# A change to a kernel

A Trainium2 kernel in raw Bass. Each change is traced through the code before it is run; then its result is given, and at the end why.

## The inputs

From the reference program:

~~~python
kernel_name = 'mk_gnn_ffn_d1_gnn_r8_d37eb0'
~~~

The reference program's inputs, by name, type and shape:

~~~text
x: float32 [6250, 256]
src: int32 [100000]
dst: int32 [100000]
L0_gnn_W1: float32 [512, 256]
L0_gnn_g1: float32 [512]
L0_gnn_b1: float32 [512]
L0_gnn_W2: float32 [256, 512]
L0_gnn_g2: float32 [256]
L0_gnn_b2: float32 [256]
L0_ffn_W1: float32 [256, 1024]
L0_ffn_b1: float32 [1024]
L0_ffn_Wg: float32 [1024, 8]
L0_ffn_bg: float32 [8]
L0_ffn_Wd: float32 [8, 1024, 256]
L0_ffn_bd: float32 [8, 256]
~~~

## The kernel

This version passes the check below. Parts that the changes do not touch are left out, as marked.

~~~python
from contextlib import ExitStack
import concourse.bass as bass
from concourse import mybir
F32, F16, I32, F32R = mybir.dt.float32, mybir.dt.float16, mybir.dt.int32, mybir.dt.float32r
ACT = mybir.ActivationFunctionType
ALU = mybir.AluOpType
AX = mybir.AxisListType
P = 128
N, C, IC, HID, NEXP, NE = 6250, 256, 512, 1024, 8, 100000
EPS = 1e-5
NT = -(-N // P)
NP_ = NT * P
LAST = N - (NT - 1) * P
KC, KI, KH = C // P, IC // P, HID // P
WIN = 5
# ... lines 16 to 20 left out
NADJ = max(DENSE)
NG = NT - DENSE[0]
NBUILT = NT - NADJ
HALF = 64
WJ = -(-HALF // WIN)
WP = NADJ * P // HALF
# ... lines 27 to 51 left out
def gnn_ffn_kernel(nc, x, src, dst, w1t, g1, b1, w2t, g2, b2, fw1, fb1, fwg, fbg, fwd, fbd, out, upto=99):
    with ExitStack() as ctx:
        m = Names()
        m.sem = lambda name: ctx.enter_context(nc.semaphore(name))
# ... lines 56 to 67 left out
        base = 16512
        def at(name, off, shape, dt):
            return nc.alloc_sbuf_tensor_at(name, shape, dt, offset=base + off)
        R1, R2, R3, R4, R5 = 0, 52224, 102400, 152576, 177664
# ... lines 72 to 77 left out
        m.agg1 = at("agg1", R2, [P, KC, NP_], F32)
        m.agg2 = at("agg2", R1, [P, KC, NP_], F32)
        m.adj = at("adj", R3, [P, 3, P, NT], F16)
        m.grows = at("grows", R3 + 37632, [P, GR, BT, 2 * C], F16)
        m.tmp_g = at("tmp_g", R1 + 50176, [P, 2, C], F32)
# ... lines 83 to 91 stand in the diff
        m.h23 = at("h23", R3, [P, 2, NP_], F32)
        m.end = END
        take = Place(m, R5)
        def small(name, shape, dt):
            return take(name, [P, *shape], dt)
        m.keyrem = small("keyrem", [2, WJ, WP], F32)
        m.gsrc = small("gsrc", [NG, TPG], I32)
# ... lines 99 to 122 left out
        m.alpha = small("alpha", [KH], F32)
# ... lines 124 to 135 left out
        m.src_pad = nc.dram_tensor("src_pad", [EPAD], I32, kind="Internal").ap()
        m.dst_pad = nc.dram_tensor("dst_pad", [EPAD], I32, kind="Internal").ap()
        m.edge_rows = nc.dram_tensor("edge_rows", [NROWS, 2 * P], I32, kind="Internal").ap()
        m.first_dram = nc.dram_tensor("first_dram", [(NT + 1) * P], F32, kind="Internal").ap()
        m.xn_dram = nc.dram_tensor("xn_dram", [NP_, 2 * C], F16, kind="Internal").ap()
        m.w1_dram = nc.dram_tensor("w1_dram", [W1ITEMS, P, 2 * 512], F16, kind="Internal").ap()
        m.wd_dram = nc.dram_tensor("wd_dram", [WDITEMS, P, 2 * 512], F16, kind="Internal").ap()
# ... lines 143 to 149 stand in the diff
        args.x, args.src, args.dst, args.out = x, src, dst, out
        args.w1t, args.g1, args.b1, args.w2t, args.g2, args.b2 = w1t, g1, b1, w2t, g2, b2
        args.fw1, args.fb1, args.fwg, args.fbg, args.fwd, args.fbd = fw1, fb1, fwg, fbg, fwd, fbd
        m.s_align = [m.sem(f"align_{n}") for n in ("dve", "rowi", "edges", "keyw", "keyt")]
# ... lines 154 to 157 left out
        m.agg = aggregate_tensors(m)
# ... lines 159 to 166 left out
        m.gw = gate_weights(m)
# ... lines 168 to 173 left out
class Place:
    def __init__(self, m, start):
        self.m, self.next = m, start
    def __call__(self, name, shape, dt):
        size = mybir.dt.size(dt)
        for n in shape[1:]:
            size *= n
        t = self.m.at(name, self.next, shape, dt)
# ... lines 182 to 187 stand in the diff
        if meanwhile:
            meanwhile(eng)
        eng.wait_ge(t.s_edges, 16 * WJ)
        dstv = t.edges[:, :, P:2 * P]
        srcv = t.edges[:, :, 0:P]
        eng.tensor_tensor(t.dl[:, :, :], dstv, m.w5[:WP, :].unsqueeze(2).to_broadcast([WP, WJ, P]), ALU.subtract).then_inc(t.s_dve, 1)
        eng.tensor_scalar(t.chunk[:, :, :], srcv, 7, None, ALU.arith_shift_right).then_inc(t.s_dve, 1)
        eng.tensor_scalar(t.lowi[:, :, :], srcv, P - 1, None, ALU.bitwise_and).then_inc(t.s_dve, 1)
        eng.wait_ge(t.s_dve, 3)
        eng.scalar_tensor_tensor(t.keyw[:, :, :], t.dl[:, :, :], float(NT), t.chunk[:, :, :], ALU.mult, ALU.add).then_inc(t.s_keyw, 1)
        eng.tensor_copy(t.lowf[:, :, :], t.lowi[:, :, :]).then_inc(t.s_keyw, 1)
        flat = m.keyrem[:, :, :, :].rearrange("e k j p -> e (k j) p")
        for b in range(-(-2 * WJ // 8)):
            n = min(8, 2 * WJ - 8 * b)
            eng.wait_ge(t.s_keyt, b + 1)
            last = eng.tensor_copy(flat[:, 8 * b:8 * b + n, :], m.ps[:, b, 0:n * WP].rearrange("e (k p) -> e k p", p=WP))
        last.then_inc(t.s_dve, 1)
        eng.wait_ge(t.s_dve, 4)
    elif name == "gpsimd":
        eng.wait_ge(t.s_rowi, 1)
        for j in range(WJ):
            eng.indirect_dma_start(t.edges[:, j, :], None, m.edge_rows,
                                   bass.IndirectOffsetOnAxis(ap=t.rowi[:, j:j + 1], axis=0)).then_inc(t.s_edges, 16)
    elif name == "tensor":
        eng.wait_ge(t.s_keyw, 2)
# ... lines 213 to 231 left out
def prepare(nc, m, a):
# ... lines 233 to 249 left out
    cnt, first = take("cnt", [P, NT], F32), take("first", [P, NT], F32)
# ... lines 251 to 262 left out
    S = m.short_sem
    s_x, s_heads, s_pads, s_pad_mem, s_copy, s_rows = S("a_x"), S("a_heads"), S("a_pads"), S("a_pad_mem"), S("a_copy"), S("a_rows")
    s_const, s_headf, s_headp, s_nrow, s_near, s_first, s_firstT = S("a_const"), S("a_headf"), S("a_headp"), S("a_nrow"), m.sem("a_near"), S("a_first"), S("a_firstT")
# ... lines 266 to 268 left out
    s_wm, s_wmT, s_vare, s_rstd, s_par, s_xtail = S("a_wm"), S("a_wmT"), S("a_vare"), S("a_rstd"), S("a_par"), S("a_xtail")
    with nc.Block() as block:
# ... lines 271 to 326 left out
        def _(pool):
# ... lines 328 to 332 left out
            for mat in (m.id32, m.id16):
                pool.affine_select(out=mat[:, :], in_=mat[:, :], compare_op=ALU.not_equal, fill=1.0,
                                   base=0, pattern=[[-1, P]], channel_multiplier=1).then_inc(s_const, 1)
# ... lines 336 to 442 left out
def build_table1(nc, m, a):
    scale, shift = m.at("t1_scale", m.work, [P, NT], F32), m.at("t1_shift", m.work + 224, [P, NT], F32)
    s_scale, s_xs, s_hi, s_lo = m.sem("b_scale"), m.sem("b_xs"), m.sem("b_hi"), m.sem("b_lo")
    groups = table_groups()
    last = len(groups) - 1
    ours = [g for g in range(last) if g % 4 == 3]
    s_xd, s_out = m.sem("b_xd"), m.sem("b_out")
    with nc.Block() as block:
# ... lines 451 to 478 left out
        def _(act):
            def normalise(g):
                t0, k = groups[g]
# ... lines 482 to 498 left out
        self.nd = DENSE[second]
# ... lines 500 to 527 left out
def aggregate_tensors(m):
# ... lines 529 to 536 left out
    a.loc, a.base = take("x_loc", [P, XT], F32), take("x_base", [P, 1], F32)
# ... lines 538 to 541 left out
    a.first, a.sel, a.pick = take("x_first", [P, NT], F32), take("x_sel", [P, NT], F32), take("x_pick", [P, NT], F32)
# ... lines 543 to 546 left out
    S = m.sem
# ... lines 548 to 550 left out
    a.s_kept, a.s_back = [S(f"agg_kept{q}") for q in range(3)], [S(f"agg_back{q}") for q in range(3)]
# ... lines 552 to 558 left out
def convert(m, a, args):
# ... lines 560 to 562 left out
    def kind(n):
# ... lines 564 to 568 left out
    def load(sp, n):
        what, i = kind(n)
        if what == "x":
            if i < XITEMS - 1:
                from_, to = args.x[2 * i * P:2 * (i + 1) * P, :].rearrange("(t p) c -> p t c", p=P), raw(n).rearrange("p (t c) -> p t c", c=C)
            else:
                sp.wait_ge(a.s_zero, 2)
                from_, to = args.x[(NT - 1) * P:N, :], raw(n)[:LAST, 0:C]
        elif what == "w1":
            k, half = divmod(i, 2)
            from_, to = args.fw1[k * P:(k + 1) * P, half * 512:(half + 1) * 512], raw(n)
        else:
            e, k = divmod(i, KH // 2)
            from_, to = args.fwd[e, 2 * k * P:2 * (k + 1) * P, :].rearrange("(t p) c -> p t c", p=P), raw(n).rearrange("p (t c) -> p t c", c=C)
        sp.dma_start(to, from_).then_inc(a.s_raw[n % 2], 16)
    def store(sp, n):
        what, i = kind(n)
        sp.wait_ge(a.s_cvlo, n + 1)
        if what == "x":
            k = min(2, NT - 2 * i)
            to = m.xn_dram[2 * i * P:(2 * i + k) * P, :].rearrange("(t p) c -> p t c", p=P)
            from_ = parts(n)[:, 0:512 * k].rearrange("p (t c) -> p t c", c=512)
        else:
            to, from_ = (m.w1_dram if what == "w1" else m.wd_dram)[i, :, :], parts(n)
        sp.dma_start(to, from_).then_inc(a.s_put[n % 2], 16)
    def high(act, n):
# ... lines 595 to 611 left out
        else:
            k = i % (KH // 2)
            for t in range(2):
                last = act.activation(parts(n)[:, t * C:(t + 1) * C], raw(n)[:, t * C:(t + 1) * C], ACT.Copy,
                                      scale=m.alpha[:, 2 * k + t:2 * k + t + 1])
# ... lines 617 to 635 left out
    def first(dve):
        dve.scalar_tensor_tensor(a.xshift[:, :], m.mean[:, :], -1.0, m.rstd[:, :], ALU.mult, ALU.mult).then_inc(a.s_zero, 1)
    return load, store, high, low, first
def aggregate(nc, m, args, second, table, agg, dis):
    a = m.agg
    p = Plan(second)
    nd, ng, nbat, blk0, bat0, gb0, batches, finished = p.nd, p.ng, p.nbat, p.blk0, p.bat0, p.gb0, p.batches, p.finished
# ... lines 643 to 649 left out
    def again(eng, before, each, after=None):
# ... lines 651 to 693 left out
    def v_main(dve):
        if second:
            cv_first(dve)
        for k in range(nd + 2):
            mine = batches(k - 1)
            groups = groups_of(k - 1) if not second else ()
# ... lines 700 to 730 left out
    def v_again(dve):
        def before():
            def link(ins):
                ins.then_inc(a.x_init, 1)
                before.n += 1
                dve.wait_ge(a.x_init, before.n)
# ... lines 737 to 758 left out
        def each(it):
            def link(ins, n):
                ins.then_inc(a.x_chain, 1)
                dve.wait_ge(a.x_chain, it * CHAIN + n)
# ... lines 763 to 778 left out
            dve.sem_inc(a.x_at, 1)
# ... lines 780 to 788 left out
            dve.sem_inc(a.x_tmp, 1)
# ... lines 790 to 838 left out
    def t_main(pe):
# ... lines 840 to 842 left out
        for i in range(nd + 1):
            if i < nd:
                acc = m.ps[:, 3 + i % 2, :]
# ... lines 846 to 853 stand in the diff
            mine = batches(i)
            groups = groups_of(i) if not second else ()
            for c in range(NT):
                if c % 3 == 0 and c // 3 < len(groups):
                    build_group(pe, groups[c // 3])
# ... lines 859 to 869 left out
    def t_again(pe):
        def each(it):
            pe.wait_ge(a.x_at, it + 1)
            pe.sem_inc(a.x_seen, 1)
# ... lines 874 to 885 left out
    def a_build(act, n):
# ... lines 887 to 890 left out
        half, j, first = window(2 * g)
# ... lines 892 to 894 left out
    def a_dense_lo(act, i):
        b = p.dense[i]
        act.wait_ge(a.s_dense, blk0 + i + 1)
        act.activation(m.tmp_d[:, i % 2, :], m.ps[:, 3 + i % 2, C:2 * C], ACT.Copy, scale=dis[:, b:b + 1]).then_inc(a.s_dhi, 1)
    def a_gather_lo(act, g):
        act.wait_ge(a.s_gused, bat0 + PT * (g + 1))
        act.activation(m.tmp_g[:, g % 2, :], m.ps[:, 5 + g % 2, C:2 * C], ACT.Copy, scale=dis[:, g:g + 1]).then_inc(a.s_ghi, 1)
    def a_out(act, b, at, s_tp, n, s_out):
        act.wait_ge(s_tp, n)
        act.activation(agg[:, :, b * P:(b + 1) * P], m.ps[:, 7, at:at + C].rearrange("p (h d) -> p h d", h=KC),
                       ACT.Copy).then_inc(s_out, 1)
    def a_main(act):
        for k in range(nd + 2):
            groups = groups_of(k - 1) if not second else ()
# ... lines 909 to 937 left out
    def p_again(pool):
        def each(it):
            pool.wait_ge(a.x_idx, it * 32 + 32)
            pool.sem_inc(a.x_seen, 1)
            for j in range(XT):
                pool.indirect_dma_start(m.xrows[:, j, :], None, m.table_dram,
                                        bass.IndirectOffsetOnAxis(ap=a.src[:, j:j + 1], axis=0)).then_inc(a.x_gat, 16)
        again(pool, lambda: None, each)
# ... lines 946 to 955 stand in the diff
                for n in items(k - 2):
                    cv_store(sp, n)
                    if n + 2 < NITEM:
# ... lines 959 to 961 left out
        else:
            for q in range(NADJ):
                sp.wait_ge(a.s_loop, q + 1)
                sp.dma_start(m.adj_dram[ORDER[q] - NBUILT, :, :, :], m.adj[:, q % 3, :, :]).then_inc(a.s_kept[q % 3], 16)
            for q in range(3):
                sp.wait_ge(a.s_kept[q], 16 * len(range(q, NADJ, 3)))
    def s_again(sp):
        def each(it):
            sp.wait_ge(a.x_at, it + 1)
            sp.sem_inc(a.x_seen, 1)
            at = sp.value_load(a.at_i[0:1, 0:1], min_val=0, max_val=NE)
            for to, pad in ((a.src, m.src_pad), (a.dst, m.dst_pad)):
                sp.dma_start(to[:, :], pad[bass.ds(at, XT * P)].rearrange("(p j) -> p j", j=XT)).then_inc(a.x_idx, 16)
# ... lines 975 to 995 left out
def f32r_halves(dve, act, raw, hi, lo, s_in, n_in, s_hi, n_hi, s_lo):
    if act is not None:
        act.wait_ge(s_in, n_in)
        act.activation(hi, raw, ACT.Copy).then_inc(s_hi, 1)
    if dve is not None:
        dve.wait_ge(s_hi, n_hi)
        dve.tensor_tensor(lo, raw, hi.bitcast(F32), ALU.subtract).then_inc(s_lo, 1)
def linear1(nc, m, a):
# ... lines 1004 to 1007 left out
    S = m.middle_sem
# ... lines 1009 to 1039 left out
            def step(s, par, n):
                if n is None or n + 1 < NSB:
                    low(s + 1, 1 - par)
                if n is None or n >= 1:
                    stats(s - 1)
# ... lines 1045 to 1058 left out
            def step(s, par, n):
                if n is None or n + 1 < NSB:
                    high(s + 1, 1 - par)
                if n is None or n >= 1:
                    evacuate(s - 1, 1 - par)
# ... lines 1064 to 1070 left out
            def step(s, par, n):
                pe.wait_ge(s_ulo, s + 1)
                for q in range(2):
                    pe.wait_ge(s_h, 2 * s + (q + 1))
                    for f in (2 * q, 2 * q + 1):
                        for n, (w, u) in enumerate(((w_hi, u_hi), (w_lo, u_hi), (w_hi, u_lo))):
                            for k in range(KC):
                                last = pe.matmul(m.ps[:, 4 * par + f, 0:SB], w[:, k, f * P:(f + 1) * P], u[:, par, k, :],
                                                 start=n == 0 and k == 0, stop=n == 2 and k == KC - 1)
                    last.then_inc(s_mm, 1)
            walk(pe, step)
def chain_on(m, dve):
    def link(ins):
        m.chained += 1
        ins.then_inc(m.s_chain, 1)
        dve.wait_ge(m.s_chain, m.chained)
    return link
def norm1(nc, m, a):
# ... lines 1089 to 1097 left out
    S = m.middle_sem
    s_raw, s_whi, s_wlo, s_ve, s_mh, s_rs = S("e_raw"), S("e_whi"), S("e_wlo"), S("e_ve"), S("e_mh"), S("e_rs")
    s_b, s_bp, s_top, s_topT, s_sc, s_scB = S("e_b"), S("e_bp"), S("e_top"), S("e_topT"), S("e_sc"), S("e_scB")
    with nc.Block() as block:
# ... lines 1102 to 1126 left out
        def _(dve):
# ... lines 1128 to 1136 left out
            dve.scalar_tensor_tensor(bnd[:, :], bnd[:, :], float(N) ** 0.5 + 1.0, babs[:, :], ALU.mult, ALU.add).then_inc(s_b, 1)
# ... lines 1138 to 1143 left out
            dve.tensor_scalar(one[:, 3:4].bitcast(I32), one[:, 2:3].bitcast(I32), 0x7F800000, None, ALU.bitwise_and).then_inc(s_sc, 1)
# ... lines 1145 to 1152 left out
def linear2(nc, m, a):
# ... lines 1154 to 1156 left out
    S = m.middle_sem
# ... lines 1158 to 1162 left out
    s_out = S("f_out")
    h_of = (m.h01, m.h23)
    def walk(step):
        def run(eng):
            for n in range(4):
                step(eng, n, n, n // 2, n)
            with eng.Fori(1, NT // 4 - 1) as k:
                for q in range(4):
                    step(eng, 4 * k + q, q, 2 * k + q // 2, None)
            for n in range(NT // 4 * 4 - 4, NT):
                step(eng, n, n % 4, n // 2, n)
        return run
    with nc.Block() as block:
        @block.sync
        def _(sp):
# ... lines 1178 to 1183 stand in the diff
            dve.sem_inc(s_tlo, 4)
            def split(i, par, pair):
                cols = bass.ds(i * P, P)
                dve.wait_ge(s_r, pair + 1)
# ... lines 1188 to 1196 left out
            def low(i, bank):
                dve.wait_ge(s_thi, i + 1)
                dve.scalar_tensor_tensor(m.table2[:, bass.ds(i, 1), C:].rearrange("p a c -> p (a c)"), m.ps[:, bank, 0:C],
                                         m.dis2[:, bass.ds(i, 1)], m.table2[:, bass.ds(i, 1), :C].rearrange("p a c -> p (a c)"),
                                         ALU.mult, ALU.subtract).then_inc(s_tlo, 1)
            def step(dve, i, q, pair, n):
                if n is None or n + 1 < NT:
                    split(i + 1, (q + 1) % 2, pair + q % 2)
                if n is None or n >= 1:
                    low(i - 1, (q - 1) % 4)
# ... lines 1207 to 1210 left out
        def _(act):
# ... lines 1212 to 1216 left out
            def high(i, bank):
                act.wait_ge(s_mm, i + (1 + 2))
                act.activation(m.table2[:, bass.ds(i, 1), :C].rearrange("p a c -> p (a c)"), m.ps[:, bank, 0:C], ACT.Copy,
                               scale=m.dis2[:, bass.ds(i, 1)]).then_inc(s_thi, 1)
            def step(act, i, q, pair, n):
                if q % 2 == 0 and (n is None or n + 2 < NT):
                    relu(pair + 1, 2 * P if n is None or n + 3 < NT else P)
                if n is None or n >= 1:
                    high(i - 1, (q - 1) % 4)
# ... lines 1226 to 1229 left out
        def _(pe):
            pe.sem_inc(s_mm, 2)
            def step(pe, i, q, pair, n):
                pe.wait_ge(s_split, i + 1)
                pe.wait_ge(s_tlo, i + 1)
                for k, (h, w) in enumerate(((h_hi, m.w2_hi), (h_hi, m.w2_lo), (h_lo, m.w2_hi))):
                    for f in range(KI):
                        last = pe.matmul(m.ps[:, q, 0:C], h[:, q % 2, f, :], w[:, f, :],
                                         start=k == 0 and f == 0, stop=k == 2 and f == KI - 1)
                last.then_inc(s_mm, 1)
            walk(step)(pe)
def finish_gnn(nc, m, a):
    RT, GT = 12, 4
    RG = RT // GT
    xr = m.at("x_ring", m.ring_at, [P, RT, C], F32)
    xnr = m.at("xn_ring", m.ring_at + RT * C * 4, [P, RT, 2 * C], F16)
    take = Place(m, m.work)
    mv2 = take("mv2", [P, KC, 2], F32)
    e2, ve2, mh, rs2 = take("e2", [P, 1], F32), take("ve2", [P, KC], F32), take("mh2", [P, NT], F32), take("rs2", [P, KC], F32)
    a2, b2, tmp = take("a2", [P, KC], F32), take("b2c", [P, KC], F32), take("tmp2", [P, KC], F32)
    st3, mv3 = take("st3", [P, NT, 6], F32), take("mv3", [P, NT, 2], F32)
    ve3, rs3, shift3 = take("ve3", [P, NT], F32), take("rs3", [P, NT], F32), take("shift3", [P, NT], F32)
# ... lines 1252 to 1258 stand in the diff
    gw = m.gw
    with nc.Block() as block:
        @block.sync
        def _(sp):
            def load(q):
                t0, k = groups[q]
                at = t0 % RT
                if t0 + k < NT:
                    sp.dma_start(xr[:, at:at + k, :], a.x[t0 * P:(t0 + k) * P, :].rearrange("(t p) c -> p t c", p=P)).then_inc(s_in[q % RG], 16)
# ... lines 1268 to 1291 stand in the diff
            pool.memset(mh[:, :], -0.5).then_inc(s_mh, 1)
            pool.wait_ge(s_mh, 1)
            pool.wait_ge(s_ve, 1)
            pool.tensor_tensor(rs2[:, :], ve2[:, :], mh[:, :KC], ALU.pow).then_inc(s_rs, 1)
            for q, (t0, k) in enumerate(groups):
                t = slice(t0, t0 + k)
                pool.wait_ge(s_ve3, q + 1)
                pool.tensor_tensor(rs3[:, t], ve3[:, t], mh[:, t], ALU.pow).then_inc(s_rs3, 1)
        @block.vector
        def _(dve):
# ... lines 1302 to 1305 left out
            link(last)
            dve.scalar_tensor_tensor(ve2[:, :], e2[:, 0:1].to_broadcast([P, KC]), EPS, mv2[:, :, 1], ALU.mult, ALU.add).then_inc(s_ve, 1)
            dve.wait_ge(s_rs, 1)
# ... lines 1309 to 1318 stand in the diff
                at = t0 % RT
                dve.wait_ge(s_in[q % RG], 32 * (q // RG + 1))
                dve.wait_ge(s_h, g + 1)
                dve.scalar_tensor_tensor(m.rows[:, t0:t0 + k, 0:C], m.ps[:, g % 4, 0:k * C].rearrange("p (t c) -> p t c", c=C), 0.0,
                                         xr[:, at:at + k, :], ALU.max, ALU.add).then_inc(s_x1, 1)
            def stats(g):
                t0, k = pairs[g]
                q = t0 // GT
                dve.wait_ge(s_x1, g + 1)
                for i in range(t0, t0 + k):
                    dve.bn_stats(st3[:, i, :], m.rows[:, i, 0:C]).then_inc(s_sum, 1)
                if t0 + k == sum(groups[q]):
                    first, n = groups[q]
                    t = slice(first, first + n)
                    dve.wait_ge(s_sum, first + n)
# ... lines 1334 to 1336 left out
                    dve.tensor_scalar(ve3[:, t], mv3[:, t, 1], XSCALE ** -2, EPS * XSCALE ** -2, ALU.mult, ALU.add).then_inc(s_ve3, 1)
            def shifts(q):
                first, n = groups[q]
                t = slice(first, first + n)
                dve.wait_ge(s_rs3, q + 1)
                dve.scalar_tensor_tensor(shift3[:, t], mv3[:, t, 0], -1.0, rs3[:, t], ALU.mult, ALU.mult).then_inc(s_shift3, 1)
            for g in range(len(pairs) + 1):
                if g < len(pairs):
                    residual(g)
                if g >= 1:
                    stats(g - 1)
                if g >= 4 and g % 2 == 0:
# ... lines 1349 to 1354 stand in the diff
                t0, k = groups[q]
                for h in range(KC):
                    v = m.agg2[:, h, t0 * P:(t0 + k) * P]
                    last = act.activation(v, v, ACT.Identity, bias=b2[:, h:h + 1], scale=a2[:, h:h + 1])
                last.then_inc(s_v, 1)
# ... lines 1360 to 1366 stand in the diff
            AHEAD = 4
            for q in range(AHEAD):
                affine(q)
            for q in range(len(groups)):
                normalise(q)
                if q + AHEAD < len(groups):
                    affine(q + AHEAD)
        @block.tensor
        def _(pe):
            for g, (t0, k) in enumerate(pairs):
                q = t0 // GT
                if t0 % GT == 0:
                    pe.wait_ge(s_in[q % RG], 32 * (q // RG + 1))
# ... lines 1380 to 1390 left out
            pe.wait_ge(s_wg, 1)
def ffn_scales(m, a):
# ... lines 1393 to 1400 left out
    S = m.sem
# ... lines 1402 to 1404 left out
    def on_sync(nc, sp):
# ... lines 1406 to 1408 left out
        sp.dma_start(wg_abs[:, :, :], a.fwg.rearrange("(k p) e -> p k e", p=P)).then_inc(s_b1, 16)
    def on_scalar(act):
        def load(k):
            act.dma_start(wd_raw[:, k % 2, :, :], a.fwd[:, k * P:(k + 1) * P, :].rearrange("e p c -> p e c")).then_inc(s_wdp[k % 2], 16)
# ... lines 1413 to 1432 left out
        link = chain_on(m, dve)
# ... lines 1434 to 1466 left out
def ffn(nc, m, a):
    m.wd = m.at("wd", m.wd_at, [P, NEXP, KH // 2, 2, 2, C], F16)
    take = Place(m, m.ff_at + 8192)
    m.xt_hi, m.xt_lo = take("xt_hi", [P, 2, KC, 2 * P], F16), take("xt_lo", [P, 2, KC, 2 * P], F16)
    m.hf = take("hf", [P, KH, 2 * P], F32)
    m.h_hi, m.h_lo = take("h16_hi", [P, 2, KH, 2 * P], F16), take("h16_lo", [P, 2, KH, 2 * P], F16)
    assert take.next <= m.ring_at
    m.hidden = hidden_semaphores(m, "hid")
# ... lines 1475 to 1481 stand in the diff
    u.first = 0
    u.tr = m.sem(f"{tag}_tr")
    u.xthi = m.sem(f"{tag}_xthi")
# ... lines 1485 to 1492 left out
def pe_ahead(pe, u):
    pe.sem_inc(u.up, 2 * KH)
    pe.sem_inc(u.done, 2)
def dve_ahead(dve, u):
    dve.sem_inc(u.xt, 1)
    dve.sem_inc(u.split, KH)
def pe_transpose(pe, m, u, i, rows, ntile):
    pe.wait_ge(u.xt, i + (u.first + 1))
# ... lines 1501 to 1524 left out
def act_hidden(act, m, u, i, par, ntile, nxt):
    n = ntile * P
    i = i + u.first
    def high(h):
        if h in DVE_HIGH:
            return
        act.wait_ge(u.gelu, i * KH + (h + 1 + UB))
        act.activation(m.h_hi[:, par, h, 0:n], m.hf[:, h, 0:n], ACT.Copy, scale=m.beta[:, h:h + 1]).then_inc(u.hi, 1)
    for h in range(KH):
        act.wait_ge(u.up, i * KH + (h + 1 + 2 * KH))
        act.wait_ge(u.split, i * KH + (h + 1))
        act.activation(m.hf[:, h, 0:n], m.ps[:, h % UB, 0:n], ACT.Gelu, bias=m.b1f[:, h:h + 1],
                       scale=m.unscale[:, 0:1]).then_inc(u.gelu, 1)
        if h == 0:
            act.wait_ge(u.done, i + 1)
        else:
            high(h - 1)
        if h == 3 and nxt:
            act_xt(act, m, u, i + 1 - u.first, 1 - par, nxt)
    high(KH - 1)
def dve_xt(dve, m, u, i, par, ntile):
    i = i + u.first
    dve.wait_ge(u.xthi, i + 1)
    dve.tensor_tensor(m.xt_lo[:, par, :, 0:ntile * P],
                      m.ps[:, TBANK, :].rearrange("p (k n) -> p k n", k=KC)[:, :, 0:ntile * P],
                      m.xt_hi[:, par, :, 0:ntile * P], ALU.subtract).then_inc(u.xt, 1)
def dve_hidden(dve, m, u, i, par, ntile, nxt, between={}):
# ... lines 1552 to 1554 left out
    for h in range(KH):
        if h in DVE_HIGH:
            dve.wait_ge(u.gelu, i * KH + (h + 1 + UB))
            dve.tensor_scalar(m.h_hi[:, par, h, 0:n], m.hf[:, h, 0:n], m.beta[:, h:h + 1], None, ALU.mult).then_inc(u.own, 1)
            dve.wait_ge(u.own, i * len(DVE_HIGH) + (DVE_HIGH.index(h) + 1))
        else:
            highs += 1
            dve.wait_ge(u.hi, i * (KH - len(DVE_HIGH)) + highs)
        dve.scalar_tensor_tensor(m.h_lo[:, par, h, 0:n], m.hf[:, h, 0:n], m.beta[:, h:h + 1], m.h_hi[:, par, h, 0:n],
                                 ALU.mult, ALU.subtract).then_inc(u.split, 1)
        if h == 3 and nxt:
            dve_xt(dve, m, u, i + 1 - u.first, 1 - par, nxt)
        if h in between:
            between[h]()
# ... lines 1569 to 1575 stand in the diff
    g.wg_raw, g.wg = take("wg_raw", [P, KH, NEXP], F32), take("wg", [P, KH, 2 * NEXP], F16)
    g.bg = take("bgB", [P, NEXP], F32)
    g.next = take.next
    g.s_w1, g.s_par = m.sem("i_w1"), m.sem("i_par")
    return g
def gate(nc, m, a):
    rows = m.rows
    wg, bg = m.gw.wg, m.gw.bg
# ... lines 1584 to 1592 left out
    padi, prow = take("padi", [1, NEXP], I32), take("prow", [P, RW], F32)
# ... lines 1594 to 1602 left out
    S = m.sem
# ... lines 1604 to 1610 left out
    NPAIR = NT // 2
    LB, RB = (5, 7), 6
    tiles = lambda i: 1 if i == NPAIR else 2
    def steps(eng, step):
        for i in range(4):
            step(eng, i, i % 2, i)
        with eng.Fori(2, NPAIR // 2 - 1) as k:
            step(eng, 2 * k, 0, None)
            step(eng, 2 * k + 1, 1, None)
        for i in range(NPAIR - 2, NPAIR + 1):
            step(eng, i, i % 2, i)
    with nc.Block() as block:
        @block.sync
        def _(sp):
# ... lines 1625 to 1628 left out
            sp.dma_start(m.bd[:, :, :].rearrange("p e c -> p (e c)"), bass.AP(a.fbd.tensor, 0, [[0, P], [1, NEXP * C]])).then_inc(m.s_bd, 16)
            sp.wait_ge(s_const, 8)
            sp.dma_start(m.sorted_rows[NEXP * REG:NEXP * REG + P, :], prow[:, :]).then_inc(s_padded, 16)
            sp.wait_ge(s_pads, 1)
            for e in range(NEXP):
                at = sp.value_load(padi[0:1, e:e + 1], min_val=e * REG, max_val=e * REG + NP_)
                sp.dma_start(m.sorted_rows[bass.ds(at, P), :], prow[:, :]).then_inc(s_padded, 16)
            sp.wait_ge(s_probS, 1)
            sp.dma_start(m.prob_dram.rearrange("(t p) c -> t (p c)", p=P), probT[:, :]).then_inc(m.s_prob, 16)
# ... lines 1638 to 1644 stand in the diff
            pool.wait_ge(s_init, 3)
            pool.affine_select(out=tri[:, :], in_=tri[:, :], compare_op=ALU.is_ge, fill=0.0,
# ... lines 1647 to 1653 stand in the diff
            pool.iota(tv[:, :], [[1, 64]], base=0, channel_multiplier=0, allow_small_or_imprecise_dtypes=True).then_inc(s_const, 1)
            pool.wait_ge(s_const, 8)
            LATE = 6
            for i in range(NPAIR + 1 + LATE):
                if i <= NPAIR:
# ... lines 1659 to 1661 left out
                    pool.tensor_copy(stage[:, i % 2, 0:n, :], rows[:, 2 * i:2 * i + n, 0:C]).then_inc(s_stage, 1)
                if i >= LATE:
                    pool.wait_ge(s_slot, i - LATE + 1)
                    for t in range(2 * (i - LATE), 2 * (i - LATE) + tiles(i - LATE)):
                        n = P if t < NT - 1 else LAST
                        pool.indirect_dma_start(m.sorted_rows, bass.IndirectOffsetOnAxis(ap=slot[:n, t:t + 1], axis=0),
                                                rows[:n, t, :], None).then_inc(s_scat, 16)
            pool.wait_ge(s_scat, 16 * NT)
        @block.tensor
        def _(pe):
            pe_ahead(pe, u)
            pe.wait_ge(s_const, 8)
# ... lines 1674 to 1696 left out
            def step(pe, i, par, n):
                nxt = 0 if n == NPAIR else 1 if n == NPAIR - 1 else 2
                between = {}
                if nxt:
                    between[1] = lambda: transpose(i + 1, 1 - par, nxt)
                if n is None or n >= 3:
                    between[4] = lambda: ranks(pe, i - 3, 1 - par, 2, n)
                pe_hidden(pe, m, u, i, par, 1 if n == NPAIR else 2, between)
                if n is None or n >= 1:
                    logits(pe, i - 1, 1 - par, 2)
# ... lines 1707 to 1714 left out
        def _(act):
            act.sem_inc(u.gelu, UB)
            act_xt(act, m, u, 0, 0, 2)
            def step(act, i, par, n):
                nxt = 0 if n == NPAIR else 1 if n == NPAIR - 1 else 2
                act_hidden(act, m, u, i, par, 1 if n == NPAIR else 2, nxt)
            steps(act, step)
            act.wait_ge(s_oh, NPAIR + 1)
            act.activation(lg[:, 0:NT, :], lg[:, 0:NT, :], ACT.Exp).then_inc(s_ex, 1)
        @block.vector
        def _(dve):
            link = chain_on(m, dve)
            dve_ahead(dve, u)
            dve.sem_inc(s_lgfree, 2)
            link(dve.memset(ones16[:, :], 1.0))
            dve.wait_ge(s_const, 8)
            def choose(dve, i, par, ntile):
# ... lines 1732 to 1742 left out
                dve.sem_inc(s_lgfree, 1)
# ... lines 1744 to 1750 left out
            def place(dve, i, par, ntile):
# ... lines 1752 to 1761 left out
                dve.tensor_copy(slot[:, bass.ds(2 * i, ntile)], slotf[:, t]).then_inc(s_slot, 1)
            def step(dve, i, par, n):
                nxt = 0 if n == NPAIR else 1 if n == NPAIR - 1 else 2
                between = {}
                if n is None or n >= 4:
                    between[0] = lambda: place(dve, i - 4, par, 2)
                if n is None or n >= 2:
                    between[3] = lambda: choose(dve, i - 2, par, 2)
                dve_hidden(dve, m, u, i, par, 1 if n == NPAIR else 2, nxt, between)
# ... lines 1771 to 1801 left out
            dve.reciprocal(m.probs[:, :], m.probs[:, :]).then_inc(s_prob, 1)
            dve.wait_ge(s_probT, 1)
            dve.tensor_copy(probT[:, :], m.ps[:NT, 3, 0:P]).then_inc(s_probS, 1)
def experts(nc, m, a):
    RB4 = 4
    take = Place(m, m.rows_at)
    r = take("in_rows", [P, RB4, 2, RW], F32)
    x1t, outt = take("x1_rows", [P, 2, 2, C], F32), take("out_rows", [P, 2, 2, C], F32)
# ... lines 1810 to 1812 left out
    assert take.next <= m.ff_at
    u = m.hidden
    u.first = -(-NT // 2)
    S = m.sem
# ... lines 1817 to 1822 stand in the diff
    with nc.Block() as block:
        @block.sync
        def _(sp):
            def load(i, q):
                for j in range(2):
                    at = sp.value_load(m.tile_row[0:1, bass.ds(2 * i + j, 1)], min_val=0, max_val=NEXP * REG)
                    sp.dma_start(r[:, q, j, :], m.sorted_rows[bass.ds(at, P), :]).then_inc(s_row[q], 16)
            for i in range(RB4):
                load(i, i)
            with sp.Fori(1, NPAIR // RB4) as k:
                for q in range(RB4):
                    sp.wait_ge(s_used, k * RB4 + (q + 1 - RB4))
                    load(k * RB4 + q, q)
        @block.gpsimd
        def _(pool):
            pool.wait_ge(m.s_prob, 16)
            for i in range(NPAIR + 1):
                par, q = i % 2, i % RB4
                if i >= 2:
                    pool.wait_ge(s_st[par], 32 * (i // 2))
                    pool.sem_inc(s_used, 1)
# ... lines 1844 to 1856 stand in the diff
        @block.tensor
        def _(pe):
            def transpose(i, par, q, uses):
                pe.wait_ge(s_row[q], uses)
                pe_transpose(pe, m, u, i, lambda j, k: r[:, q, j, k * P:(k + 1) * P], 2)
            def down(pe, i, par):
                for j in range(2):
                    e = pe.value_load(m.tile_exp[0:1, bass.ds(2 * i + j, 1)], min_val=0, max_val=NEXP - 1)
                    if j == 0:
                        pe.wait_ge(u.split, KH * i + KH * (u.first + 2))
# ... lines 1867 to 1874 left out
            def step(i, q, k):
                par = q % 2
                pe_hidden(pe, m, u, i, par, 2, {1: lambda: transpose(i + 1, 1 - par, (q + 1) % RB4, k * 32 + 32 * (1 + (q + 1) // RB4))})
                down(pe, i - 1, 1 - par)
# ... lines 1879 to 1881 left out
            with pe.Fori(0, (NPAIR - 2) // RB4) as k:
                for q in range(1, RB4 + 1):
                    step(k * RB4 + q, q, k)
            last = (NPAIR - 2) // RB4
            for q in range(1, NPAIR - 1 - last * RB4):
                step(last * RB4 + q, q, last)
# ... lines 1888 to 1911 stand in the diff
                for j in range(2):
                    dve.wait_ge(s_y, 2 * i + (j + 3))
                    last = dve.scalar_tensor_tensor(outt[:, par, j, :], y[:, par, j, :], pr[:, par, j, :], x1t[:, par, j, :], ALU.mult, ALU.add)
                last.then_inc(s_out, 1)
            dve_xt(dve, m, u, 0, 0, 2)
            dve_hidden(dve, m, u, 0, 0, 2, 2)
            with dve.Fori(0, (NPAIR - 2) // 2) as k:
# ... lines 1919 to 1946 left out
~~~

## The check

Each version is built for the chip and then run in the instruction-level simulator with its race detector on. The run must end, and the outputs must be finite and agree with the reference within bounds. A version can fail by a data race, a semaphore race, a deadlock, NaN or inf, wrong values, a read of memory that it has not written, or a refusal by the build. The simulator fills memory that was never written with NaN and refuses most reads of bytes that still belong to an earlier tile. The race detector takes semaphore waits and drains, with what follows from them, as order. Queue order serves between TensorE's matmuls and transposes, except in the row-tile case below; on another engine it does not order a compute instruction's write after an earlier compute instruction's read, whatever the distance. It also counts as data races, when nothing orders them, two engines on one PSUM bank and 32-partition quadrant, reads included; two matmuls from different row tiles of one tiling mode into one bank and quadrant; and two Pool instructions in which different Q7 cores both read or both write the same 16 partitions, the cores being counted from each operand's start partition. A wait on an engine's compute instruction covers its earlier compute instructions. Most reads of SBUF or PSUM bytes last written under another tensor's name are refused, padding included.

## Change 1, to the kernel above

~~~diff
--- before.py
+++ after.py
@@ -83,9 +83,9 @@
         m.xrows = at("xrows", R3 + 37632, [P, XT, 2 * C], F16)
         m.oh_x = at("oh_x", R3 + 54016, [P, XT, P], F16)
         m.wd_at, m.rows_at = R1, R1 + 4 * NEXP * KH * C
-        m.ff_at = m.rows_at + 50400
+        m.ff_at = m.rows_at + 50784
         m.ring_at = m.ff_at + 36864
-        assert m.ring_at + 24576 <= R5
+        assert m.ring_at + 24576 <= R5 + 2 * WJ * WP * 4
         m.rows = at("rows", m.rows_at, [P, NT, RW], F32)
         m.w1 = at("fw1_parts", m.ff_at, [P, W1ITEMS, 2, 512], F16)
         m.h01 = at("h01", R1, [P, 2, NP_], F32)
@@ -143,7 +143,6 @@
         m.table_dram = nc.dram_tensor("table_dram", [NP_, 2 * C], F16, kind="Internal").ap()
         m.adj_dram = nc.dram_tensor("adj_dram", [NADJ, P, P, NT], F16, kind="Internal").ap()
         m.sorted_rows = nc.dram_tensor("sorted_rows", [(NEXP + 1) * REG, RW], F32, kind="Internal").ap()
-        m.x1_dram = nc.dram_tensor("x1_dram", [NP_, C], F32, kind="Internal").ap()
         m.prob_dram = nc.dram_tensor("prob_dram", [NP_, 1], F32, kind="Internal").ap()
         m.s_chain, m.chained = m.sem("chain"), 0
         args = Names()
@@ -182,6 +181,8 @@
         self.next += -(-size // 32) * 32
         assert self.next <= self.m.end, (name, self.next - self.m.end)
         return t
+def back_slot(i):
+    return -i % 3
 def align_edges(m, t, eng, name, meanwhile=None):
     if name == "vector":
         eng.tensor_copy(t.rowi[:, :], m.row0[:WP, :]).then_inc(t.s_rowi, 1)
@@ -846,8 +847,8 @@
                 if blk0 + i >= 2:
                     pe.wait_ge(a.s_dev, blk0 + i - 1)
                 if second:
-                    pe.wait_ge(a.s_back[i % 3], 16 * (i // 3 + 1))
-                    adj = m.adj[:, i % 3, :, :]
+                    pe.wait_ge(a.s_back[back_slot(i)], 16 * (i // 3 + 1))
+                    adj = m.adj[:, back_slot(i), :, :]
                 else:
                     pe.wait_ge(a.s_loop, PLACE[i] + 1)
                     adj = m.adj[:, PLACE[i] % 3, :, :]
@@ -946,10 +947,10 @@
     def s_main(sp):
         if second:
             for k in range(nd + 3):
-                if k < nd:
+                if 2 <= k < nd:
                     if k >= 3:
                         sp.wait_ge(a.s_dense, blk0 + k - 2)
-                    sp.dma_start(m.adj[:, k % 3, :, :], m.adj_dram[k, :, :, :]).then_inc(a.s_back[k % 3], 16)
+                    sp.dma_start(m.adj[:, back_slot(k), :, :], m.adj_dram[k, :, :, :]).then_inc(a.s_back[back_slot(k)], 16)
                 if k == 0:
                     cv_load(sp, 0)
                     cv_load(sp, 1)
@@ -1178,6 +1179,9 @@
             for t in range(0, NT, 7):
                 sp.wait_ge(s_tlo, t + 7 + 4)
                 store_table(sp, m, m.table2, t, t + 7, s_out)
+                if (t + 7) * P >= NP_ // 2 > t * P:
+                    for k in range(2):
+                        sp.dma_start(m.adj[:, back_slot(k), :, :], m.adj_dram[k, :, :, :]).then_inc(m.agg.s_back[back_slot(k)], 16)
             sp.wait_ge(s_out, 16 * (NT // 7))
         @block.vector
         def _(dve):
@@ -1252,7 +1256,7 @@
     S = m.sem
     s_ve, s_mh, s_rs, s_aff, s_v, s_sum = (S("g_" + n) for n in ("ve", "mh", "rs", "aff", "v", "sum"))
     s_h, s_x1, s_ve3, s_rs3, s_shift3, s_wg = (S("g_" + n) for n in ("h", "x1", "ve3", "rs3", "shift3", "wg"))
-    s_in, s_out = [S(f"g_in{q}") for q in range(RG)], [S(f"g_out{q}") for q in range(RG)]
+    s_in = [S(f"g_in{q}") for q in range(RG)]
     pairs = [(2 * g, min(2, NT - 2 * g)) for g in range(-(-NT // 2))]
     groups = [(GT * q, min(GT, NT - GT * q)) for q in range(-(-NT // GT))]
     done = [-(-(t0 + k) // 2) for t0, k in groups]
@@ -1268,24 +1272,15 @@
                 else:
                     sp.dma_start(xr[:LAST, at, :], a.x[t0 * P:N, :]).then_inc(s_in[q % RG], 16)
                 sp.dma_start(xnr[:, at:at + k, :], m.xn_dram[t0 * P:(t0 + k) * P, :].rearrange("(t p) c -> p t c", p=P)).then_inc(s_in[q % RG], 16)
-            def store(q):
-                t0, k = groups[q]
-                if q >= RG:
-                    sp.wait_ge(s_out[q % RG], 16 * (q // RG))
-                sp.dma_start(m.x1_dram[t0 * P:(t0 + k) * P, :].rearrange("(t p) c -> p t c", p=P),
-                             m.rows[:, t0:t0 + k, 0:C]).then_inc(s_out[q % RG], 16)
             for q in range(RG):
                 load(q)
-            sp.dma_start(gw.wg_raw[:, :, :], a.fwg.rearrange("(k p) e -> p k e", p=P)).then_inc(gw.s_par, 16)
-            sp.dma_start(gw.bg[:, :], bass.AP(a.fbg.tensor, 0, [[0, P], [1, NEXP]])).then_inc(gw.s_par, 16)
-            for q in range(len(groups)):
+            for q in range(len(groups) - RG):
                 sp.wait_ge(s_x1, done[q])
-                store(q)
-                if q + RG < len(groups):
-                    load(q + RG)
+                load(q + RG)
+                if q == 3:
+                    sp.dma_start(gw.wg_raw[:, :, :], a.fwg.rearrange("(k p) e -> p k e", p=P)).then_inc(gw.s_par, 16)
+                    sp.dma_start(gw.bg[:, :], bass.AP(a.fbg.tensor, 0, [[0, P], [1, NEXP]])).then_inc(gw.s_par, 16)
             sp.dma_start(m.w1[:, :, :, :].rearrange("p n h c -> p n (h c)"), m.w1_dram.rearrange("n p f -> p n f")).then_inc(gw.s_w1, 16)
-            for q in range(RG):
-                sp.wait_ge(s_out[q], 16 * len(range(q, len(groups), RG)))
             sp.wait_ge(gw.s_w1, 16)
         @block.gpsimd
         def _(pool):
@@ -1309,10 +1304,6 @@
             link(dve.tensor_tensor(a2[:, :], m.bn_g2[:, :], rs2[:, :], ALU.mult))
             link(dve.tensor_tensor(tmp[:, :], mv2[:, :, 0], a2[:, :], ALU.mult))
             dve.tensor_tensor(b2[:, :], m.bn_b2[:, :], tmp[:, :], ALU.subtract).then_inc(s_aff, 1)
-            dve.wait_ge(gw.s_par, 32)
-            link(dve.tensor_tensor(gw.wg_raw[:, :, :], gw.wg_raw[:, :, :], m.alpha[:, :].unsqueeze(2).to_broadcast([P, KH, NEXP]), ALU.mult))
-            link(dve.tensor_copy(gw.wg[:, :, 0:NEXP], gw.wg_raw[:, :, :]))
-            dve.tensor_tensor(gw.wg[:, :, NEXP:], gw.wg_raw[:, :, :], gw.wg[:, :, 0:NEXP], ALU.subtract).then_inc(s_wg, 1)
             def residual(g):
                 t0, k = pairs[g]
                 q = t0 // GT
@@ -1349,6 +1340,12 @@
                     shifts(g // 2 - 2)
             for q in range((len(pairs) - 1) // 2 - 1, len(groups)):
                 shifts(q)
+            dve.reciprocal(m.rows[:, :, C + 1], rs3[:, :])
+            dve.tensor_copy(m.rows[:, :, C + 2], mv3[:, :, 0])
+            dve.wait_ge(gw.s_par, 32)
+            link(dve.tensor_tensor(gw.wg_raw[:, :, :], gw.wg_raw[:, :, :], m.alpha[:, :].unsqueeze(2).to_broadcast([P, KH, NEXP]), ALU.mult))
+            link(dve.tensor_copy(gw.wg[:, :, 0:NEXP], gw.wg_raw[:, :, :]))
+            dve.tensor_tensor(gw.wg[:, :, NEXP:], gw.wg_raw[:, :, :], gw.wg[:, :, 0:NEXP], ALU.subtract).then_inc(s_wg, 1)
         @block.scalar
         def _(act):
             def affine(q):
@@ -1360,7 +1357,6 @@
             def normalise(q):
                 t0, k = groups[q]
                 act.wait_ge(s_shift3, q + 1)
-                act.wait_ge(s_out[q % RG], 16 * (q // RG + 1))
                 for i in range(t0, t0 + k):
                     act.activation(m.rows[:, i, 0:C], m.rows[:, i, 0:C], ACT.Identity, bias=shift3[:, i:i + 1], scale=rs3[:, i:i + 1])
             act.wait_ge(s_aff, 1)
@@ -1475,7 +1471,7 @@
     gate(nc, m, a)
     experts(nc, m, a)
 UB = 4
-DVE_HIGH = (2, 6)
+DVE_HIGH = (1, 4, 6)
 TBANK = 4
 def hidden_semaphores(m, tag):
     u = Names()
@@ -1569,7 +1565,7 @@
 REG = 6400
 MAXT = 56
 assert MAXT * P >= N + NEXP * (P - 1) - P + 1 and REG >= NP_ + P
-RW = C + 1
+RW = C + 3
 def gate_weights(m):
     g = Names()
     take = Place(m, m.work + 6144)
@@ -1638,7 +1634,7 @@
             sp.wait_ge(s_padded, 16 * (NEXP + 1))
         @block.gpsimd
         def _(pool):
-            pool.iota(rows[:, :, RW - 1].bitcast(I32), [[P, NT]], base=0, channel_multiplier=1).then_inc(s_const, 1)
+            pool.iota(rows[:, :, C].bitcast(I32), [[P, NT]], base=0, channel_multiplier=1).then_inc(s_const, 1)
             pool.memset(tri[:, :], 1.0).then_inc(s_init, 1)
             pool.memset(prow[:, :], 0.0).then_inc(s_init, 1)
             pool.memset(valid[:, :], 1.0).then_inc(s_init, 1)
@@ -1647,7 +1643,7 @@
                                base=-1, pattern=[[1, P]], channel_multiplier=-1).then_inc(s_const, 1)
             pool.affine_select(out=valid[:, :], in_=valid[:, :], compare_op=ALU.is_ge, fill=0.0,
                                base=LAST - 1, pattern=[[0, 1]], channel_multiplier=-1).then_inc(s_const, 1)
-            pool.iota(prow[:, RW - 1:RW].bitcast(I32), [[0, 1]], base=N, channel_multiplier=0).then_inc(s_const, 1)
+            pool.iota(prow[:, C:C + 1].bitcast(I32), [[0, 1]], base=N, channel_multiplier=0).then_inc(s_const, 1)
             pool.iota(prio[:, :], [[-1, NEXP]], base=NEXP, channel_multiplier=0, allow_small_or_imprecise_dtypes=True).then_inc(s_const, 1)
             for t in (run, m.reg_base):
                 pool.iota(t[:, :], [[REG, NEXP]], base=0, channel_multiplier=0, allow_small_or_imprecise_dtypes=True).then_inc(s_const, 1)
@@ -1817,6 +1813,7 @@
     s_bd, s_y, s_out, s_used = m.s_bd, S("j_y"), S("j_out"), S("j_used")
     s_row = [S(f"j_row{q}") for q in range(RB4)]
     s_gx = [S("j_gx0"), S("j_gx1")]
+    s_xt1 = S("j_x1")
     s_st = [S("j_st0"), S("j_st1")]
     NPAIR = MAXT // 2
     DB = 5
@@ -1844,13 +1841,12 @@
                 if i < NPAIR:
                     pool.wait_ge(s_row[q], 32 * (i // RB4 + 1))
                     for j in range(2):
-                        token = bass.IndirectOffsetOnAxis(ap=r[:, q, j, RW - 1:RW].bitcast(I32), axis=0)
-                        pool.indirect_dma_start(x1t[:, par, j, :], None, m.x1_dram, token).then_inc(s_gx[par], 16)
+                        token = bass.IndirectOffsetOnAxis(ap=r[:, q, j, C:C + 1].bitcast(I32), axis=0)
                         pool.indirect_dma_start(pr[:, par, j, :], None, m.prob_dram, token).then_inc(s_gx[par], 16)
                 if i >= 1:
-                    pool.wait_ge(s_out, i)
+                    pool.wait_ge(s_out, i + 2)
                     for j in range(2):
-                        pool.indirect_dma_start(a.out, bass.IndirectOffsetOnAxis(ap=r[:, (i - 1) % RB4, j, RW - 1:RW].bitcast(I32), axis=0),
+                        pool.indirect_dma_start(a.out, bass.IndirectOffsetOnAxis(ap=r[:, (i - 1) % RB4, j, C:C + 1].bitcast(I32), axis=0),
                                                 outt[:, 1 - par, j, :], None, bounds_check=N - 1, oob_is_err=False).then_inc(s_st[1 - par], 16)
             for par in range(2):
                 pool.wait_ge(s_st[par], 32 * (NPAIR // 2))
@@ -1888,24 +1884,35 @@
             pe_hidden(pe, m, u, NPAIR - 1, 1, 2, {})
             down(pe, NPAIR - 2, 0)
             down(pe, NPAIR - 1, 1)
-        def steps(eng, step):
-            step(0, 0, 2, True)
-            with eng.Fori(0, (NPAIR - 2) // 2) as k:
-                step(2 * k + 1, 1, 2, False)
-                step(2 * k + 2, 0, 2, False)
-            step(NPAIR - 1, 1, 0, False)
         @block.scalar
         def _(act):
+            def residual(i, par, q, k):
+                act.wait_ge(s_row[q], 32 * k + 32)
+                act.wait_ge(s_out, i + (1 - 2 + 2))
+                for j in range(2):
+                    last = act.activation(x1t[:, par, j, :], r[:, q, j, 0:C], ACT.Identity,
+                                          bias=r[:, q, j, C + 2:C + 3], scale=r[:, q, j, C + 1:C + 2])
+                last.then_inc(s_xt1, 1)
             act_xt(act, m, u, 0, 0, 2)
-            steps(act, lambda i, par, nxt, first: act_hidden(act, m, u, i, par, 2, nxt))
+            act_hidden(act, m, u, 0, 0, 2, 2)
+            residual(0, 0, 0, 0)
+            with act.Fori(0, (NPAIR - 4) // 4) as k:
+                for q in range(1, 5):
+                    act_hidden(act, m, u, 4 * k + q, q % 2, 2, 2)
+                    residual(4 * k + q, q % 2, q % 4, k + q // 4)
+            for i in range((NPAIR - 4) // 4 * 4 + 1, NPAIR):
+                act_hidden(act, m, u, i, i % 2, 2, 2 if i < NPAIR - 1 else 0)
+                residual(i, i % 2, i % 4, i // 4)
         @block.vector
         def _(dve):
             dve.sem_inc(s_y, 2)
+            dve.sem_inc(s_out, 2)
             dve.wait_ge(s_bd, 16)
             def results(i, par, k):
                 e = [dve.value_load(m.tile_exp[0:1, bass.ds(2 * i + j, 1)], min_val=0, max_val=NEXP - 1) for j in range(2)]
                 dve.wait_ge(u.done, i + (u.first + 3))
-                dve.wait_ge(s_gx[par], k * 64 + 64)
+                dve.wait_ge(s_gx[par], k * 32 + 32)
+                dve.wait_ge(s_xt1, i + 1)
                 for j in range(2):
                     dve.scalar_tensor_tensor(y[:, par, j, :], m.ps[:, DB + j, 0:C], m.inv_g[:, 0:1],
                                              bd[:, bass.ds(e[j], 1), :].rearrange("p a c -> p (a c)"), ALU.mult, ALU.add).then_inc(s_y, 1)
~~~

### Trace

1. Hunks in order.
- Layout: `ff_at` +384 bytes, `ring_at` with it; the assert admits 2\*WJ\*WP\*4 bytes past R5.
- `x1_dram` removed.
- `back_slot(i) = -i % 3` added; PE and sync in the second aggregate use it for `m.adj` and `s_back`.
- `s_main` starts at k = 2; blocks 0 and 1 are loaded from linear2's sync queue.
- finish_gnn: `s_out`, `store` and the matching waits removed; the `wg_raw`/`bg` loads and the DVE work on them moved; two DVE writes to columns C+1 and C+2 of `rows`.
- `DVE_HIGH` becomes (1, 4, 6).
- `RW` = 259, token in column C.
- experts: the x1 gather goes; ACT `residual` writes `x1t`, with semaphore `s_xt1`; `s_out` starts at 2; `s_gx` steps by 32.

2. Bytes. NT = 49, `rows_at` = 65536. `rows` takes 49\*259\*4 = 50764 of 50784. `ff_at` = 116320, a multiple of 32. The ffn area is 8192 + 2048 + 2048 + 8192 + 8192 + 8192 = 36864, so `take.next` equals `ring_at` = 153184 exactly and its assert holds. The ring ends at 177760, 96 bytes past R5 = 177664. WJ = 13 and WP = 2\*NADJ, so the slack is 208\*NADJ bytes, enough with NADJ ≥ 1. `prow` rounds to 1056 bytes before and after. `in_rows` grows by 64 bytes.

3. Do those 96 bytes hold live data? R5 begins with `keyrem`, written in `align_edges` for building adjacency. The second aggregate takes its dense blocks from `adj_dram`, and the ring is first used in finish_gnn after it. The overwritten name is `keyrem`; `xnr` is written by DMA before its reads. No printed later reader of `keyrem` exists. Users of `ring_at` in omitted gate lines cannot be checked.

4. Does the early adjacency load hit live `h23`? One adj slot is 128\*49\*2 = 12544 bytes, exactly 3136 float columns. Slot 0 is the first half of plane 0 of `h23`; slot 2 starts 25088 bytes in, the first half of plane 1. `back_slot(0)` = 0 and `back_slot(1)` = 2, so only columns below 3136 are hit. The condition holds only at t = 21: 28\*128 = 3584 ≥ 3136 > 2688; at t = 14, 2688 fails, and at t = 28, 3584 is not below 3136.

5. There `sp.wait_ge(s_tlo, t + 7 + 4)` is 32 = 4 + 28 lows, so `low(27)` is complete. DVE ran `split(28)` before it, so columns up to 3711 are split. `split` waited on `s_r`, which covers the ACT relu of those pairs; `low(27)` waited on `s_thi`, so ACT and PE work behind it is also done. Later relus touch higher pairs. Closed by that wait. The source `adj_dram` was finished by the `s_kept` waits on sync.

6. Slots in the second aggregate: i = 0, 1, 2, 3, 4 give 0, 2, 1, 0, 2. Each slot's semaphore sees `i // 3 + 1` loads of 16. Block 2 goes to slot 1 with linear2 over; k = 3 overwrites slot 0 after `s_dense` ≥ blk0 + 1, block 0 done. The two early DMAs use separate semaphores, so no mixed count arises. `s_back` comes from `m.sem`, created in `aggregate_tensors` beforehand.

7. finish_gnn sync: 13 groups, RG = 3. `range(len(groups) - RG)` is q = 0..9, each waiting `done[q]` then loading q + 3, through 12. Ring reuse is covered since `s_x1` follows DVE's read of `xr` and its wait on `s_h` from PE. The `w1` load now starts after group 9 rather than 12. Does that hurt? It writes 116320..124512, past `rows` (ends 116300) and below the ring; `agg2` ends at 50176. Nothing printed in finish_gnn lives there.

8. `normalise` without the `s_out` wait: the wait protected the x1 store, now gone; `s_shift3` still orders ACT after `bn_stats`. The last residual rows of tile 48 beyond LAST are stale `xr` data of the same name, finite as before.

9. New DVE ops: `reciprocal(rows[:, :, C+1], rs3)` follows `shifts(12)`, which waited `s_rs3` ≥ 13, so Pool wrote all 49 columns. `mv3` is DVE's own; is its read ordered? DVE's write of `mv3` feeds `ve3`, then `s_ve3`, Pool, `s_rs3`, and DVE's wait: a full chain. ACT writes only columns 0:C, so no overlap. The next linked op increments the chain and `s_wg` comes last, covering both writes. The moved wg block keeps its `s_par` ≥ 32 wait, and sync issues those loads at q = 3 without any wait on DVE's block.

10. Values: `rs3` = XSCALE/std, and `rows` = x1\*rs3 − mean\*rs3. ACT computes rows\*(1/rs3) + mean = x1, in fp32. Scale is column C+1 and bias C+2, as written. Scatter sends all 259 columns; `prow` is zeroed and its iota comes after `s_init` ≥ 3, so pads are finite with token N, dropped by `bounds_check=N - 1`.

11. `DVE_HIGH` with h = 1: can DVE write `h_hi[par, 1]` while the down product of i−2 reads it? DVE waits for gelu(1) of i. ACT issues gelu(1) only after its h = 0 branch waited `u.done` ≥ i + 1, two of which are preset. So PE's reads of i−2 are over. Counts: `u.hi` 5 per pair, `u.own` 3 per pair; gate runs 25 pairs and `u.first` = 25, so offsets 125 and 75 match, given `highs` restarts per call. The h = 0 high still comes from ACT after gelu(1), before it is needed; no cycle.

12. Expert trips for ACT, NPAIR = 28: i = 0, then Fori 0..5 with q = 1..4 gives 1..24, then 25, 26, 27. For k = 2, q = 4: i = 12, slot 0, par 0, `k + q // 4` = 3, wait `s_row[0]` ≥ 128, the fourth load. Correct. `nxt` is 0 only at 27. ACT operands are SBUF with [P,1] scale and bias, legal.

13. `x1t` reuse: residual(2) waits `s_out` ≥ 3 = 2 preset + results(0). DVE reads after `s_xt1` ≥ i + 1. Pool stores i−1 after `s_out` ≥ i + 2, results(i−1). Right offset.

14. Can sync overwrite `r[q]` under ACT? Load i+4 waits `s_used` ≥ i + 1, incremented at Pool trip i + 2 after the store of i, which follows results(i), which waited residual(i). Closed. `outt` remains guarded: gather i follows `s_st` of i−2, and DVE waits `s_gx[par]` ≥ 32k + 32, two DMAs of 16 per trip. The waited count is final before the next gather on that parity.

15. Deadlock: residual(i) needs results(i−2). Those need down(i−2), which needs hidden work up to i−1, and residual(i−2), earlier on ACT. Where DVE calls `results` is left out; called after dve_hidden(i−1) or within dve_hidden(i), act_hidden(i) has already supplied everything. No cycle in either place.

16. Weighing: no fault found. The riskiest new access is the early DMA into `h23` bytes, closed by `s_tlo` ≥ 32 and the exact half-plane size; second is ACT's read of `r`, closed by the chain in step 14. Remaining doubt sits in omitted users of `ring_at`, `keyrem` and `RW`. The expectation is a pass.

Verdict before the run: it passes the check (chance of passing: 82 in 100).

### Result

The version passed the check. It also gave the right result on a Trainium2 chip.

## Why change 1 passed

A near version read memory that it had not written, or went out of bounds:

~~~text
RuntimeError: Attempt to read data for sbuf tensor rows_59 (id: 16) accessed memory that's potentially conflicting with
  - table2_51 (line 70, 
~~~

From that version to this one:

~~~diff
--- before.py
+++ after.py
@@ -84,5 +84,5 @@
         m.oh_x = at("oh_x", R3 + 54016, [P, XT, P], F16)
         m.wd_at, m.rows_at = R1, R1 + 4 * NEXP * KH * C
-        m.ff_at = m.rows_at + 50976
+        m.ff_at = m.rows_at + 50784
         m.ring_at = m.ff_at + 36864
         assert m.ring_at + 24576 <= R5 + 2 * WJ * WP * 4
@@ -1566,5 +1566,5 @@
 MAXT = 56
 assert MAXT * P >= N + NEXP * (P - 1) - P + 1 and REG >= NP_ + P
-RW = C + 4
+RW = C + 3
 def gate_weights(m):
     g = Names()
~~~

The easiest break is in the widened rows. `RW = C + 3` is 259 columns, and Pool's scatter sends all of `rows[:n, t, :]`, so each column needs a writer under the name `rows`. Columns 0 to 255 come from finish_gnn's residual into `m.rows[:, t0:t0 + k, 0:C]`. Column C comes from the gate's `pool.iota(rows[:, :, C].bitcast(I32), ...)`. Columns C+1 and C+2 come from `dve.reciprocal(m.rows[:, :, C + 1], rs3[:, :])` and `dve.tensor_copy(m.rows[:, :, C + 2], mv3[:, :, 0])`. 256 + 1 + 2 = 259, so none is left over.

The near version has `RW = C + 4`, and the lines that differ add no write to column C+3. A full-row read then reaches bytes last written as another tensor, which the message states: a read of `rows_59` conflicts with `table2_51`. The reader is likely the scatter; the message names no instruction. The rule is the check's own: most reads of SBUF or PSUM bytes last written under another tensor's name are refused, padding included.

The early `m.adj` load over `h23` also holds: at t = 21 it waits for `s_tlo` ≥ 32, so `low(27)` is past, and each loaded slot ends at float column 3136 of its plane, below the 3584 columns of tiles 0 to 27. The chip run gave the right result.

The trace in hindsight. The forecast was right. The gap is in steps 9 and 10: they give the writers of C+1 and C+2 and say "Scatter sends all 259 columns", but never close the coverage of `rows`, whose column C is written by the gate's iota. That coverage is what the near run turns on. Steps 4, 5, 13 and 14 close the early adjacency load and the `x1t` and `r` reuse with correct counts. Step 3 rested on left-out readers of `keyrem`, step 11 on where `highs` restarts, and step 15 on where DVE calls `results`. The pass settles these doubts for the check, and the chip run agrees.

To carry over. When a change widens a row that is later moved whole, list the writer of every column under that tensor's name and compare the total with the new width before the first full-row read.
